# A change to a kernel

A Trainium2 kernel in raw Bass. Each change is traced through the code before it is run; then its result is given, and at the end why.

## The inputs

From the reference program:

~~~python
kernel_name = 'mk_flamingo_gated_d2_seqx_r4_22df6d'
~~~

The reference program's inputs, by name, type and shape:

~~~text
x: float32 [4, 512, 512]
ctx_2048: float32 [4, 1601, 512]
mask_BxS2_bk0: bool [4, 1601]
g_xattn: float32 [2]
g_ffn: float32 [2]
L0_ffn_w_up: float32 [1024, 512]
L0_ffn_w_down: float32 [512, 1024]
L1_ffn_weight1: bfloat16 [1408, 512]
L1_ffn_weight2: bfloat16 [1408, 512]
L1_ffn_weight3: bfloat16 [512, 1408]
~~~

## The kernel

This version passes the check below. Parts that the changes do not touch are left out, as marked.

~~~python
from contextlib import ExitStack
import numpy as np
import concourse.bass as bass
from concourse import mybir
F32 = mybir.dt.float32
BF16 = mybir.dt.bfloat16
F16 = mybir.dt.float16
F32R = mybir.dt.float32r
U8 = mybir.dt.uint8
ALU = mybir.AluOpType
ACT = mybir.ActivationFunctionType
AX = mybir.AxisListType
P = 128
B, S, D = 4, 512, 512
M = 1601
ST = S // P
DC = D // P
MC = (M + P - 1) // P
ML = M - (MC - 1) * P
# ... lines 20 to 23 left out
    def __init__(self, eng, sem, i=0, per=0):
        self.eng, self.sem, self.i, self.per, self.n = eng, sem, i, per, 0
# ... lines 26 to 49 left out
def cross_attention_0(nc, shared, x_dram, ctx_dram, ctxT_dram, mask_dram, raw_dram, weights_dram, bit_raw_dram, bit_dram):
    X, ident, gates = shared["X"], shared["ident"], shared["gates"]
    with ExitStack() as stack:
        def sb(name, shape, dt=F32):
            return stack.enter_context(nc.sbuf_tensor(name, shape, dt))
        def ps(name, shape):
            return stack.enter_context(nc.psum_tensor(name, shape, F32))
        def sem(name):
            return stack.enter_context(nc.semaphore(name))
        PIECE = (M + 3) // 4
        MP = 4 * PIECE
        SCALE = float(D) ** -0.5
        K = B * ST
# ... lines 63 to 196 left out
        for step in range(K + 1):
# ... lines 198 to 208 left out
        def _(sp):
            def load_x(b, loaded):
                sp.dma_start(X[:, b * ST:(b + 1) * ST, :], x_dram[b].rearrange("(t p) d -> p t d", p=P)).then_inc(loaded, 16)
            def load_transposed(b):
                if b > 0:
                    sp.wait_ge(ctx_topped, b)
                for n in range(4):
                    if b > 0:
                        sp.wait_ge(ctxT_free, (b - 1) * 4 + n + 1)
                    cols = slice(n * PIECE, min(M, (n + 1) * PIECE))
                    sp.dma_start(CT[:, :, cols], ctxT_dram[b, :, cols].rearrange("(c p) m -> p c m", p=P)).then_inc(ctxT_loaded[n], 16)
            def load_context(b):
                for q, (c0, c1) in enumerate(GROUPS):
                    if b > 0:
                        sp.wait_ge(ctx_free, (b - 1) * 4 + q + 1)
                    if c1 < MC:
                        src = ctx_dram[b, c0 * P:c1 * P, :].rearrange("(c p) d -> p c d", p=P)
                        sp.dma_start(C[:, c0:c1, :], src).then_inc(ctx_loaded[q], 16)
# ... lines 227 to 266 left out
            for k in range(3):
                sp.wait_ge(weight_ready, (k + 1) * (N // 3))
                sp.dma_start(weights_dram[k].rearrange("(t p) d -> p t d", p=P),
                             by_tensor(k).rearrange("p (t d) -> p t d", t=row_tiles[k])).then_inc(shared["weights_stored"], 16)
            sp.wait_ge(shared["weights_stored"], 48)
        @block.gpsimd
        def _(pool):
# ... lines 274 to 294 left out
            def scale(n):
# ... lines 296 to 314 left out
        def _(dve):
# ... lines 316 to 396 left out
            def bit_scales():
# ... lines 398 to 402 left out
                nc.vector.reciprocal(bit_recip[:], shared["bit_scales"][:]).then_inc(bit_scales_ready, 1)
# ... lines 404 to 411 left out
                steps, scales = Steps(dve, ctx_scale_steps), shared["ctx_scales"]
# ... lines 413 to 425 left out
            dve.wait_ge(shared["ident_ready"], 1)
# ... lines 427 to 434 left out
            dve.wait_ge(shared["gates_ready"], 1)
# ... lines 436 to 468 left out
            dve.wait_ge(out_added, K)
        @block.scalar
        def _(act):
            def normalized(b):
# ... lines 473 to 475 left out
                for t in range(ST):
                    nc.scalar.activation(xn[:, t, :], X[:, b * ST + t, :], ACT.Identity, bias=nshift[:, t:t + 1],
                                         scale=rstd[:, t:t + 1]).then_inc(xn_ready, 1)
            def turned_x(b, t):
                u = units["x", b, t]
                act.wait_ge(tp_full, u + 1)
                nc.scalar.copy(xnT[:, :, t * P:(t + 1) * P], TP[u % 2][:].rearrange("p (c k) -> p c k", c=DC)).then_inc(tp_copied, 1)
            def turned_prob(k, n):
# ... lines 484 to 487 left out
                if n < 3:
                    nc.scalar.copy(probT[:, 4 * n:4 * n + 4, :], TP[u % 2][:].rearrange("p (c k) -> p c k", c=4)).then_inc(tp_copied, 1)
                else:
                    nc.scalar.copy(probT[0:ML, MC - 1, :], TP[u % 2][0:ML, 0:P]).then_inc(tp_copied, 1)
            def load_bits(m):
                k, n = bits[m % len(bits)]
                if k == 0:
                    src, dst = bit_raw_dram[0][n * P:(n + 1) * P, :], bit[m % 2][:]
                else:
                    c = BIT_COLS // D
                    src = bit_raw_dram[1][c * n * P:c * (n + 1) * P, :].rearrange("(c p) d -> p c d", p=P)
                    dst = bit[m % 2][:].rearrange("p (c d) -> p c d", d=D)
                act.dma_start(dst, src).then_inc(bit_loaded[m % 2], 16)
            def store_bits(m):
                k, n = bits[m]
                act.wait_ge(bit_done, m + 1)
                if k == 0:
                    dst, src = bit_dram[0][n * P:(n + 1) * P, :], bit_out[m % 2][:]
                else:
                    c = BIT_COLS // D
                    dst = bit_dram[1][c * n * P:c * (n + 1) * P, :].rearrange("(c p) d -> p c d", p=P)
                    src = bit_out[m % 2][:].rearrange("p (c d) -> p c d", d=D)
                act.dma_start(dst, src).then_inc(bit_stored[m % 2], 16)
# ... lines 511 to 513 left out
            def scale_bits(m):
# ... lines 515 to 517 left out
                nc.scalar.activation(bit[m % 2][:], bit[m % 2][:], ACT.Identity, bias=magic[:], scale=bit_recip[:, k:k + 1]).then_inc(bit_scaled, 1)
# ... lines 519 to 563 left out
        def _(pe):
            pe.wait_ge(shared["ident_ready"], 1)
# ... lines 566 to 576 left out
            def scores(k, n):
                b, t = k // ST, k % ST
                cols = slice(n * PIECE, (n + 1) * PIECE)
# ... lines 580 to 606 left out
            def read_out(k):
# ... lines 608 to 610 left out
                for q, (c0, c1) in enumerate(GROUPS):
# ... lines 612 to 624 left out
            for k in range(K + 1):
                if k < K and k % ST == 0:
                    for t in range(ST):
                        turn_x(k // ST, t)
                for n in range(4):
                    if k < K:
                        scores(k, n)
                    if k > 0:
# ... lines 633 to 639 stand in the diff
            return stack.enter_context(nc.sbuf_tensor(name, shape, dt))
        def ps(name, shape):
            return stack.enter_context(nc.psum_tensor(name, shape, F32))
        def sem(name):
            return stack.enter_context(nc.semaphore(name))
        wuT_dram, wdT_dram = bit_dram
        I = wuT_dram.shape[1]
        IC = I // P
        LEVELS = 1
        SPAN = IC >> LEVELS
# ... lines 650 to 656 left out
        had = sb("b_had", [P, DC, D], F16)
# ... lines 658 to 667 left out
        xp = [sb(f"b_x{n}", [P, ST, DC, P], F16) for n in ("hi", "lo")]
        gp = [sb(f"b_g{n}", [P, ST, IC, P], F16) for n in ("hi", "lo")]
        qm = [sb(f"b_qm{j}", [P, I]) for j in range(2)]
        qx = sb("b_qx", [P, ST, D], BF16)
        qh = sb("b_qh", [P, ST, I], BF16)
        xqT = sb("b_xqT", [P, ST, DC, P], BF16)
# ... lines 674 to 679 stand in the diff
        arec = sb("b_arec", [P, Q])
        qs = sb("b_qs", [P, Q])
        back = sb("b_back", [P, Q])
        grown = sb("b_grown", [P, Q])
        Y = [ps(f"b_y{j}", [P, I]) for j in range(2)]
        T = [ps(f"b_t{j}", [P, I]) for j in range(2)]
# ... lines 686 to 690 left out
        rstd_ready = sem("b_rstd_ready")
        xn_ready = sem("b_xn_ready")
        t_full = sem("b_t_full")
# ... lines 694 to 699 stand in the diff
        q_ready = sem("b_q_ready")
        relu_done = sem("b_relu_done")
        sq_ready = sem("b_sq_ready")
# ... lines 703 to 714 left out
        at = {u: i for i, u in enumerate(units)}
        quantized = {u: i for i, u in enumerate(u for u in units if u[0] in (0, 2))}
# ... lines 717 to 722 left out
        def _(sp):
            sp.dma_start(had[:], had_dram.rearrange("(c p) d -> p c d", p=P)).then_inc(had_loaded, 16)
            sp.dma_start(wuT[:], wuT_dram.rearrange("(c p) i -> p c i", p=P)).then_inc(wu_loaded, 16)
            sp.dma_start(wdT[:], wdT_dram.rearrange("(c p) d -> p c d", p=P)).then_inc(wd_loaded, 16)
            for stage, b, t in units:
                if stage in (1, 3):
# ... lines 729 to 731 left out
                    dst, src = (xqT, qx) if stage == 1 else (hqT, qh)
                    sp.dma_start_transpose(dst[:, t], src[:, t, :]).then_inc(turned[stage, t], 16)
        @block.gpsimd
        def _(pool):
# ... lines 736 to 745 left out
            def butterfly(src, dst, half):
# ... lines 747 to 749 left out
                (lo, hi), (total, difference) = pairs(src), pairs(dst)
                steps.did(nc.gpsimd.tensor_tensor(total, lo, hi, ALU.add))
                return nc.gpsimd.tensor_tensor(difference, lo, hi, ALU.subtract)
            def transform(k):
                pool.wait_ge(sq_ready, k + 1)
                if k > 1:
                    pool.wait_ge(t_full, quantized[2, (k - 2) // ST, (k - 2) % ST] + 1)
# ... lines 757 to 768 stand in the diff
            qsteps = Steps(dve, q_steps)
            def layernorm(b):
                ln = Steps(dve, ln_steps, b, LN_STEPS)
# ... lines 772 to 778 left out
            def weight_scales():
                wscale = shared["bit_scales"]
                steps.did(nc.vector.tensor_scalar(qscale[:, 0:1], wscale[:, 0:1], float(D) ** -0.5 / QB, None, ALU.mult))
                dve.wait_ge(shared["gates_ready"], 1)
                steps.did(nc.vector.tensor_scalar(qscale[:, 1:2], wscale[:, 1:2], gates[:, 2:3], 1.0 / QB, ALU.mult, ALU.mult))
                steps.settle()
            def rest(u):
                n, (stage, b, t) = quantized[u], u
                dve.wait_ge(t_copied, n + 1)
                high, low = xp if stage == 0 else gp
                src = T[n % 2][:, 0:width(u)].rearrange("p (c k) -> p c k", k=P)
                nc.vector.tensor_tensor(low[:, t], src, high[:, t], ALU.subtract).then_inc(rest_ready, 1)
            def scale(u):
# ... lines 792 to 808 left out
            def quantize(u):
# ... lines 810 to 814 left out
                nc.vector.tensor_scalar(out[:, t, :], qm[n % 2][:, 0:width(u)], MAGIC, None, ALU.subtract).then_inc(q_ready, 1)
# ... lines 816 to 845 left out
        def _(act):
            def normalized(b):
# ... lines 848 to 850 left out
                for t in range(ST):
                    nc.scalar.activation(xn[:, t, :], X[:, b * ST + t, :], ACT.Identity, bias=nshift[:, t:t + 1],
                                         scale=rstd[:, t:t + 1]).then_inc(xn_ready, 1)
            def copy(u):
                i, (stage, b, t) = quantized[u], u
                act.wait_ge(t_full, i + 1)
                if b > 0:
                    act.wait_ge(y_full, at[stage, b - 1, t] + 1)
                dst, n = (xp[0], D) if stage == 0 else (gp[0], I)
                nc.scalar.copy(dst[:, t], T[i % 2][:, 0:n].rearrange("p (c k) -> p c k", k=P)).then_inc(t_copied, 1)
            def move(u):
# ... lines 862 to 867 left out
                nc.scalar.activation(qm[n % 2][:, 0:w], Y[i % 2][:, 0:w], ACT.Identity, bias=magic[:], scale=qs[:, n:n + 1]).then_inc(moved, 1)
            def rise(u):
                i, k = at[u], tile(u)
                act.wait_ge(y_full, i + 1)
                if k > 1:
                    act.wait_ge(g_ready, k - 1)
# ... lines 874 to 883 stand in the diff
                        move(u)
                    elif u[0] == 1:
# ... lines 886 to 891 stand in the diff
            def transposes(u):
                i, (stage, b, t) = quantized[u], u
                if i >= 2:
                    pe.wait_ge(rest_ready, i - 1)
                if stage == 0:
                    pe.wait_ge(xn_ready, tile(u) + 1)
                    src, n = xn[:, t, :], DC
                else:
                    pe.wait_ge(g_ready, tile(u) + 1)
                    src, n = gg[tile(u) % 2][:], IC
                for c in range(n):
                    last = nc.tensor.transpose(T[i % 2][:, c * P:(c + 1) * P], src[:, c * P:(c + 1) * P], ident[:])
                last.then_inc(t_full, 1)
            def products(u):
# ... lines 906 to 915 left out
                if stage == 0:
                    pe.wait_ge(rest_ready, quantized[u] + 1)
                    pe.wait_ge(had_loaded, 16)
                    for c in range(DC):
                        for part in range(2):
                            last = nc.tensor.matmul(y[:, 0:D], xp[part][:, t, c, :], had[:, c, :], start=c == 0 and part == 0, stop=c == DC - 1 and part == 1)
                elif stage == 1:
                    pe.wait_ge(wu_loaded, 16)
                    pe.wait_ge(turned[1, t], 16 * (b + 1))
                    for half in range(2):
                        cols = slice(half * D, (half + 1) * D)
                        for c in range(DC):
                            last = nc.tensor.matmul(y[:, cols], xqT[:, t, c, :], wuT[:, c, cols], start=c == 0, stop=c == DC - 1)
                elif stage == 2:
                    pe.wait_ge(rest_ready, quantized[u] + 1)
                    for s in range(IC // SPAN):
                        cols = slice(s * SPAN * P, (s + 1) * SPAN * P)
                        for c in range(SPAN):
                            for part in range(2):
                                last = nc.tensor.matmul(y[:, cols], gp[part][:, t, s * SPAN + c, :], had[:, c, 0:SPAN * P],
                                                        start=c == 0 and part == 0, stop=c == SPAN - 1 and part == 1)
# ... lines 937 to 941 left out
                last.then_inc(y_full, 1)
            for i in range(len(units) + LAG):
                if i < len(units) and units[i][0] in (0, 2):
# ... lines 945 to 953 stand in the diff
        def ps(name, shape):
            return stack.enter_context(nc.psum_tensor(name, shape, F32))
        def sem(name):
            return stack.enter_context(nc.semaphore(name))
# ... lines 958 to 964 stand in the diff
        KA = KM + 1
        ONES = 2.0 ** 9
        RING = 4
        POOLED = [0, 1, 2, 3, 5, 6, 8, 9]
        NP = len(POOLED)
        EXPS, CHUNKS = H * MC, MC
        SUMMED = [c for c in range(MC) if c not in POOLED]
        TURN = 4
# ... lines 973 to 980 stand in the diff
        qrest = sb("c_qrest", [P, D], F16)
        QZ = [sb(f"c_qdiag{j}", [P, H, D], F16) for j in range(2)]
        K = [sb(f"c_keys{j}", [KA, H, MK], F16) for j in range(2)]
        Q = [sb(f"c_queries{j}", [KA, H, D], F16) for j in range(2)]
        VT = [sb(f"c_VT{j}", [P, MC, P]) for j in range(2)]
        prob = [sb(f"c_prob{j}", [P, H, D]) for j in range(RING)]
        psum4 = sb("c_prob_sum", [P, H, D])
        ones32 = sb("c_ones", [P, CH])
# ... lines 989 to 996 left out
        piece_max = [sb(f"c_piece_max{j}", [P, H * TB, 2]) for j in range(2)]
        nmax = sb("c_nmax", [P, TB, H])
        nrow = sb("c_nrow", [H, D], F16)
# ... lines 1000 to 1005 left out
        k_loaded = [sem(f"c_k_loaded{j}") for j in range(2)]
        v_loaded = [sem(f"c_v_loaded{j}") for j in range(2)]
        consts_ready = sem("c_consts_ready")
# ... lines 1009 to 1018 stand in the diff
        unit_read = sem("c_unit_read")
        nmax_ready = sem("c_nmax_ready")
        nrow_ready = sem("c_nrow_ready")
# ... lines 1022 to 1028 left out
        rden_ready = sem("c_rden_ready")
        out_taken = sem("c_out_taken")
        gain_ready = sem("c_gain_ready")
# ... lines 1032 to 1038 stand in the diff
                eng.wait_ge(signal, value)
        def every_slot(eng, slot):
            slot(-1, TURN - 1, False, True, True, True)
            for j in range(TURN):
                slot(j, j, True, True, True, True)
            with eng.Fori(1, G // TURN - 1) as i:
                for j in range(TURN):
                    slot(i * TURN + j, j, True, True, True, True)
            for j in range(TURN):
                g = G - TURN + j
                slot(g, j, True, g < G - 1, g < G - 2, g < G - 3)
        def turn(n, j):
            return n * 8 + 16 - 8 * j
        def place(n, k):
            if isinstance(n, int) and n < 2:
                return n * UNITS + k
            return n * UNITS + k - 1 + (k >= ROWS_AT)
        def rows_place(n):
            if isinstance(n, int) and n in (0, G - 1):
                return place(n, PAIRS - 1) + 1
            return n * UNITS + UNITS + ROWS_AT - 1
        def unit_stream(g, j, main, nxt, more):
            n = g + 1
            if not nxt:
                return []
            first = range(AHEAD, PAIRS) if not isinstance(n, int) or n > 1 else range(PAIRS)
            stream = [("pair", n, j + 1, k) for k in first]
            if more and main:
                stream += [("pair", g + 2, j + 2, k) for k in range(ROWS_AT)]
            stream += [("rows", n, j + 1, None)]
            if more and main:
                stream += [("pair", g + 2, j + 2, k) for k in range(ROWS_AT, AHEAD)]
            return stream
        def bank(unit):
            what, n, j, k = unit
            if not isinstance(n, int):
                n = j + 2 * TURN
            return (rows_place(n) if what == "rows" else place(n, k)) % 2
        block = stack.enter_context(nc.Block())
# ... lines 1078 to 1084 stand in the diff
                sp.dma_start(VT[j][0:ML, MC - 1, :], src[:, (MC - 1) * P:M, :].rearrange("o p k -> p (o k)")).then_inc(v_loaded[j], 16)
            def load_diagonal(n, j):
                sp.wait_ge(qhigh_ready, n + 1)
                if not isinstance(n, int) or n > 1:
                    sp.wait_ge(unit_full, FULL0 + place(n - 2, PAIRS - 1) + 1)
                for h in range(H):
                    head = slice(h * CH, (h + 1) * CH)
                    sp.dma_start(QZ[j][head, h, :], qhigh[j][head, :]).then_inc(diag_loaded, 16)
            load_keys(0, 0)
            load_keys(1, 1)
            sp.wait_ge(consts_ready, 3)
            load_diagonal(0, 0)
            sp.wait_ge(consts_ready, 4)
            def slot(g, j, main, nxt, more, later):
# ... lines 1099 to 1120 stand in the diff
                    for h in range(H):
                        sp.dma_start(Q[o][KM:KA, h, :], nrow[h:h + 1, :]).then_inc(nrow_loaded, 16)
            every_slot(sp, slot)
            for k in range(3):
                sp.dma_start_transpose(shared["turned_weights"][k][:], weights_dram[k]).then_inc(shared["turned_loaded"][k], 16)
        @block.gpsimd
        def _(pool):
# ... lines 1128 to 1130 left out
            def normalize(n):
                pool.wait_ge(var_ready, n + 1)
                wait(pool, xn_ready, n)
# ... lines 1134 to 1138 left out
            def rest_of_q(n, j):
                pool.wait_ge(qhigh_ready, n + 1)
                wait(pool, stacked, n * STACKS)
                nc.gpsimd.tensor_tensor(qrest[:], xn[:], qhigh[j][:], ALU.subtract).then_inc(qrest_ready, 1)
# ... lines 1143 to 1149 left out
            def add_up(g, j, i):
                c = POOLED[i]
                if i == 1:
                    wait(pool, den_done, g)
                else:
                    pool.wait_ge(sums_taken, g * NP + i)
                pool.wait_ge(exp_done, EXPS0 + g * EXPS + H * (c + 1))
# ... lines 1157 to 1186 left out
            pool.wait_ge(x_added, G)
        @block.vector
        def _(dve):
            dve.sem_inc(unit_read, UNITS0)
            def moments_begun(n):
                x = X[:, bass.ds(n, 1), :].rearrange("p o d -> p (o d)")
                wait(dve, rstd_ready, 3 * n)
# ... lines 1194 to 1204 left out
            def maximum(unit):
                what, n, j, k = unit
                dve.wait_ge(unit_full, FULL0 + place(n, k) + 1)
                nc.vector.tensor_reduce(piece_max[j % 2][:, k // 2, k % 2:k % 2 + 1], U[bank(unit)][:, :, 0:PIECE], axis=AX.XY, op=ALU.max).then_inc(unit_read, 1)
                if k == PAIRS - 1:
# ... lines 1210 to 1219 stand in the diff
                dve.wait_ge(unit_full, FULL0 + rows_place(n) + 1)
                nc.vector.tensor_scalar(nrow[:], U[bank(unit)][0:H, 0, :], 1.0 / ONES, None, ALU.mult).then_inc(unit_read, 1)
                dve.wait_ge(unit_read, UNITS0 + rows_place(n) + 1)
                dve.sem_inc(nrow_ready, 1)
            def finish(g, i):
                cols = slice(i * D // PARTS, (i + 1) * D // PARTS)
                if i == 0:
                    dve.wait_ge(den_done, g + 1)
                    wait(dve, gain_ready, g)
# ... lines 1229 to 1235 stand in the diff
                if before and not stream:
                    for i in range(PARTS):
                        finish(g - 1, i)
                for u, unit in enumerate(stream):
                    if before and 3 <= u < 3 + PARTS:
                        finish(g - 1, u - 3)
                    if later and unit[2:] == (j + 2, 0):
                        moments_begun(g + 3)
                        dve.wait_ge(stat_steps, 2 * (g + 3) + 1)
                    if unit[0] == "rows":
                        keep_rows(unit)
                    else:
                        maximum(unit)
                    if later and unit[2:] == (j + 2, 0):
# ... lines 1250 to 1259 stand in the diff
                finish(G - 1, i)
            dve.wait_ge(rden_ready, PARTS * G)
# ... lines 1262 to 1273 stand in the diff
                wait(act, qrest_ready, n)
                nc.scalar.activation(xn[:], x, ACT.Identity, bias=nshift[:], scale=rstd[:]).then_inc(xn_ready, 1)
                act.wait_ge(xn_ready, n + 1)
                if not isinstance(n, int) or n > 1:
                    act.wait_ge(stacked, (n - 1) * STACKS)
                    act.wait_ge(diag_loaded, (n - 1) * DIAGS)
                nc.scalar.copy(qhigh[j][:], xn[:]).then_inc(qhigh_ready, 1)
            def take_out(g):
                act.wait_ge(out_done, g + 1)
                wait(act, x_added, g)
                nc.scalar.activation(taken[:], O[:], ACT.Copy, scale=gates[:, 1:2]).then_inc(out_taken, 1)
            def exponentials(g, j, c):
                w = P if c < MC - 1 else ML
                for h in range(H):
                    if c == 1 and h == 0 and (not isinstance(g, int) or g > 0):
                        take_out(g - 1)
                    act.wait_ge(scores_ready, SCORES0 + g * EXPS + H * c + h + 1)
                    if h == 0:
                        act.wait_ge(pv_done, PV0 + g * CHUNKS + c - RING + 1)
                        if c >= RING and c - RING in POOLED:
                            act.wait_ge(sums_taken, g * NP + POOLED.index(c - RING) + 1)
                        elif c < RING and c - RING + MC in POOLED:
# ... lines 1296 to 1314 stand in the diff
            take_out(G - 1)
        @block.tensor
        def _(pe):
            pe.sem_inc(pv_done, PV0)
            pe.sem_inc(scores_ready, SCORES0)
            pe.sem_inc(unit_full, FULL0)
            pe.wait_ge(shared["ident_ready"], 1)
            def pair(unit):
                what, n, j, k = unit
# ... lines 1324 to 1330 stand in the diff
                    last = nc.tensor.matmul(U[bank(unit)][:, e, 0:PIECE], QZ[o][:, h, t * P:(t + 1) * P], khigh[o][:, at:at + PIECE], start=True, stop=True)
                last.then_inc(unit_full, 1)
            def rows(unit):
                n = unit[1]
                pe.wait_ge(nmax_ready, n + 1)
                pe.wait_ge(unit_read, rows_place(n) + 1)
                for t in range(TB):
                    last = nc.tensor.transpose(U[bank(unit)][0:H, 0, t * P:(t + 1) * P], nmax[:, t, :], ident[:])
                last.then_inc(unit_full, 1)
            def score(g, j, c, h):
                w, p = P if c < MC - 1 else ML + 1, j % 2
                if c == 0 and h == 0:
                    pe.wait_ge(stacked, (g + 1) * STACKS)
                    pe.wait_ge(nrow_loaded, (g + 1) * ROWS)
                pe.wait_ge(exp_done, g * EXPS + H * c + h + 1)
                nc.tensor.matmul(STp[h % 2][0:w, :], K[p][:, h, c * P:c * P + w], Q[p][:, h, :], start=True, stop=True).then_inc(scores_ready, 1)
            WHOLE = 2
            def columns(half):
                return slice(0, D) if half == WHOLE else slice(half * D // 2, (half + 1) * D // 2)
            def out(g, j, c, half):
                w, cols = P if c < MC - 1 else ML, columns(half)
                if c == 0:
                    pe.wait_ge(v_loaded[j % 2], 2 * turn(g, j % 2))
                    wait(pe, out_taken, g)
                if half != 1:
                    pe.wait_ge(exp_done, EXPS0 + g * EXPS + H * (c + 1))
# ... lines 1357 to 1364 left out
            def den(g, j, c, half):
                w, cols = P if c < MC - 1 else ML, columns(half)
                if c == SUMMED[0]:
                    wait(pe, rden_ready, PARTS * g)
# ... lines 1369 to 1373 left out
            def den_of_sum(g, half):
                cols = columns(half)
# ... lines 1376 to 1407 left out
            def slot(g, j, main, nxt, more, later):
# ... lines 1409 to 1418 left out
                HALF, PAIR = 0.53, 0.36
                weights = {gap: sum(HALF * (1 + (what != "last" and half == WHOLE)) for what, b, half in parts) for gap, parts in gaps.items()}
                per_gap = (sum(weights.values()) + PAIR * max(len(stream), UNITS)) / (H * MC)
                given, done = 0, 0.0
                def products(gap):
# ... lines 1424 to 1433 left out
                    while given < len(stream) and (done + PAIR / 2 <= upto or gap == 4 * MC + 3):
                        unit = stream[given]
# ... lines 1436 to 1453 left out
def ffn_1(nc, shared, weights_dram, out_dram):
    X, ident, ident_bf, gates = shared["X"], shared["ident"], shared["ident_bf"], shared["gates"]
    with ExitStack() as stack:
        def sb(name, shape, dt=F32):
            return stack.enter_context(nc.sbuf_tensor(name, shape, dt))
        def ps(name, shape):
            return stack.enter_context(nc.psum_tensor(name, shape, F32))
        def sem(name):
            return stack.enter_context(nc.semaphore(name))
# ... lines 1463 to 1487 left out
        unit_full = sem("d_unit_full")
# ... lines 1489 to 1520 left out
        def _(dve):
            dve.sem_inc(unit_read, 2)
            dve.sem_inc(x_added, ST)
            def layernorm(b):
# ... lines 1525 to 1530 left out
                for t in range(ST):
                    nc.vector.tensor_scalar(xn[:, bass.ds(t, 1), :], X[:, bass.ds(b * ST + t, 1), :], xmean[:, t:t + 1], rstd[:, t:t + 1],
                                            ALU.subtract, ALU.mult).then_inc(xn_ready, 1)
                steps.close()
            def rest_of_x(b):
                for t in range(ST):
                    n = b * UNITS + t
                    dve.wait_ge(act_done, n + 1)
                    cols = slice(t * P, (t + 1) * P)
                    nc.vector.tensor_tensor(xp[1][:, :, cols], U[slot(t)][:, 0, :].rearrange("p (c k) -> p c k", c=DC),
                                            xp[0][:, :, cols], ALU.subtract).then_inc(unit_read, 1)
            def hidden(b, f):
# ... lines 1543 to 1549 left out
                nc.vector.tensor_tensor(hp[1][:, f, :], hid[:], hp[0][:, f, :], ALU.subtract).then_inc(h_ready, 1)
# ... lines 1551 to 1576 left out
        def _(act):
            def high_of_x(b):
                for t in range(ST):
                    act.wait_ge(unit_full, b * UNITS + t + 1)
                    nc.scalar.copy(xp[0][:, :, t * P:(t + 1) * P], U[slot(t)][:, 0, :].rearrange("p (c k) -> p c k", c=DC)).then_inc(act_done, 1)
            high_of_x(0)
            def batch(b, more):
                for f in range(FC):
                    act.wait_ge(unit_full, b * UNITS + ST + f + 1)
# ... lines 1586 to 1590 left out
        def _(pe):
            pe.wait_ge(shared["ident_ready"], 1)
            def turn_x(b):
                for t in range(ST):
# ... lines 1595 to 1598 left out
                    last.then_inc(unit_full, 1)
            def up(b, f):
# ... lines 1601 to 1607 left out
                last.then_inc(unit_full, 1)
# ... lines 1609 to 1630 left out
def program(nc, x, ctx, mask, g_xattn, g_ffn, w_up, w_down, w1, w2, w3, had, ctxT, keys, values, out, stages="ABCD"):
    with ExitStack() as stack:
        X = stack.enter_context(nc.sbuf_tensor("x_resident", [P, B * ST, D], F32))
        ident = stack.enter_context(nc.sbuf_tensor("ident", [P, P], F32))
        ident_bf = stack.enter_context(nc.sbuf_tensor("ident_bf", [P, P], BF16))
        weight_stats = stack.enter_context(nc.sbuf_tensor("weight_stats", [P, 4], F32))
        weight_tops, bit_scales = weight_stats[:, 0:2], weight_stats[:, 2:4]
        ctx_scales = stack.enter_context(nc.sbuf_tensor("ctx_scales", [P, 4], F32))
        gates = stack.enter_context(nc.sbuf_tensor("gates", [P, 4], F32))
        graw = stack.enter_context(nc.sbuf_tensor("gates_raw", [P, 4], F32))
        def sem(name):
            return stack.enter_context(nc.semaphore(name))
        gates_loaded, gates_ready, ident_ready, id_steps, weights_stored = (
            sem(n) for n in ("gates_loaded", "gates_ready", "ident_ready", "ident_steps", "weights_stored"))
        shared = dict(X=X, ident=ident, ident_bf=ident_bf, gates=gates, gates_ready=gates_ready, ident_ready=ident_ready,
                      weights_stored=weights_stored, weight_tops=weight_tops, bit_scales=bit_scales, ctx_scales=ctx_scales)
        weights = [nc.dram_tensor(f"weights_back{k}", list(w.shape), BF16).ap() for k, w in enumerate((w1, w2, w3))]
        bit_weights = [nc.dram_tensor(f"bit_weights{k}", list(w.shape), BF16).ap() for k, w in enumerate((w_up, w_down))]
# ... lines 1649 to 1665 left out
                                                 pattern=[[-1, P]], channel_multiplier=1))
                steps.settle()
                pool.sem_inc(ident_ready, 1)
# ... lines 1669 to 1680 stand in the diff
    h = np.ones((1, 1), np.float32)
    while h.shape[0] < n:
        h = np.block([[h, h], [h, -h]])
# ... lines 1684 to 1686 left out
def kernel(**inputs):
# ... lines 1688 to 1697 left out
    laid_out["keys"] = np.ascontiguousarray(np.concatenate([groups, groups[:, :, M - 1:]], axis=2))
    laid_out["values"] = np.ascontiguousarray(groups.transpose(0, 2, 1))
    for name, a in laid_out.items():
        arrays[f"in_{name}"] = a
        args.append(nc.dram_tensor(f"in_{name}", a.shape, mybir.dt.from_np(a.dtype), kind="ExternalInput").ap())
    args.append(nc.dram_tensor("out_x", (B, S, D), F32, kind="ExternalOutput").ap())
# ... lines 1704 to 1706 left out
~~~

## The check

Each version is built for the chip and then run in the instruction-level simulator with its race detector on. The run must end, and the outputs must be finite and agree with the reference within bounds. A version can fail by a data race, a semaphore race, a deadlock, NaN or inf, wrong values, a read of memory that it has not written, or a refusal by the build. The simulator fills memory that was never written with NaN and refuses most reads of bytes that still belong to an earlier tile.

## Change 1, to the kernel above

~~~diff
--- before.py
+++ after.py
@@ -633,7 +633,7 @@
                         turn_prob(k - 1, n)
                 if k > 0:
                     read_out(k - 1)
-def ffn_0(nc, shared, bit_dram, had_dram):
+def ffn_0(nc, shared, bit_dram, had_dram, keys_dram, key_parts_dram):
     X, ident, ident_bf, gates = shared["X"], shared["ident"], shared["ident_bf"], shared["gates"]
     with ExitStack() as stack:
         def sb(name, shape, dt=F32):
@@ -674,6 +674,12 @@
         hqT = sb("b_hqT", [P, ST, IC, P], BF16)
         sq = [sb(f"b_sq{j}", [P, I]) for j in range(2)]
         gg = [sb(f"b_gg{j}", [P, I]) for j in range(2)]
+        G, MK = keys_dram.shape[0], keys_dram.shape[2]
+        KEYS_FROM, KEY_STEPS = 1, 4
+        key_scale = shared["ctx_scales"][:, 0:1]
+        kt = [sb(f"b_k{j}", [P, MK]) for j in range(2)]
+        khigh = [sb(f"b_khigh{j}", [P, MK], F16) for j in range(2)]
+        krest = [sb(f"b_krest{j}", [P, MK], F16) for j in range(2)]
         Q = 2 * B * ST
         amax = sb("b_amax", [P, Q])
         aclip = sb("b_aclip", [P, Q])
@@ -694,6 +700,11 @@
         t_copied = sem("b_t_copied")
         rest_ready = sem("b_rest_ready")
         turned = {(stage, t): sem(f"b_turned{stage}_{t}") for stage in (1, 3) for t in range(ST)}
+        k_loaded = [sem(f"b_k_loaded{j}") for j in range(2)]
+        k_scaled = sem("b_k_scaled")
+        khigh_ready = sem("b_khigh_ready")
+        krest_ready = sem("b_krest_ready")
+        k_stored = [sem(f"b_k_stored{j}") for j in range(2)]
         y_full = sem("b_y_full")
         scale_ready = sem("b_scale_ready")
         moved = sem("b_moved")
@@ -757,12 +768,21 @@
                 last = butterfly(sq[k % 2][:], gg[k % 2][:], D)
                 steps.settle()
                 last.then_inc(g_ready, 1)
+            def rest_of_keys(g):
+                pool.wait_ge(khigh_ready, 2 * g + 2)
+                if g > 1:
+                    pool.wait_ge(k_stored[g % 2], 32 * (g // 2))
+                nc.gpsimd.tensor_tensor(krest[g % 2][:], kt[g % 2][:], khigh[g % 2][:], ALU.subtract).then_inc(krest_ready, 1)
             normalize(0)
             for b in range(B):
                 if b + 1 < B:
                     normalize(b + 1)
                 for t in range(ST):
                     transform(b * ST + t)
+                    if b > 0 and t == 1:
+                        rest_of_keys(b * ST)
+                for g in range(b * ST + (b > 0), (b + 1) * ST):
+                    rest_of_keys(g)
         @block.vector
         def _(dve):
             steps = Steps(dve, dve_steps)
@@ -874,10 +894,36 @@
                 nc.scalar.activation(sq[k % 2][:], Y[i % 2][:], ACT.Relu, scale=SHRINK).then_inc(relu_done, 1)
                 act.wait_ge(relu_done, k + 1)
                 nc.scalar.square(sq[k % 2][:], sq[k % 2][:]).then_inc(sq_ready, 1)
+            def load_keys(g):
+                act.dma_start(kt[g % 2][:], keys_dram[g]).then_inc(k_loaded[g % 2], 16)
+            def store_keys(g):
+                act.wait_ge(krest_ready, g + 1)
+                for part, k in enumerate((khigh, krest)):
+                    act.dma_start(key_parts_dram[part][g], k[g % 2][:]).then_inc(k_stored[g % 2], 16)
+            def split_keys(g, step):
+                cols = slice(step % 2 * MK // 2, (step % 2 + 1) * MK // 2)
+                k, high = kt[g % 2][:, cols], khigh[g % 2][:, cols]
+                if step < 2:
+                    act.wait_ge(k_loaded[g % 2], 16 * (g // 2 + 1))
+                    nc.scalar.activation(k, k, ACT.Copy, scale=key_scale).then_inc(k_scaled, 1)
+                else:
+                    act.wait_ge(k_scaled, 2 * g + step - 1)
+                    if g > 1:
+                        act.wait_ge(k_stored[g % 2], 32 * (g // 2))
+                    nc.scalar.copy(high, k).then_inc(khigh_ready, 1)
+            load_keys(0)
+            load_keys(1)
             normalized(0)
             for i in range(len(units) + LAG):
                 if i < len(units) and units[i][0] in (0, 2):
                     copy(units[i])
+                g, step = divmod(i - KEYS_FROM, KEY_STEPS)
+                if step == 2 and 2 <= g + 1 < G + 1:
+                    store_keys(g - 1)
+                    if g + 1 < G:
+                        load_keys(g + 1)
+                if 0 <= g < G:
+                    split_keys(g, step)
                 if i >= LAG:
                     u = units[i - LAG]
                     if u[0] in (0, 2):
@@ -886,6 +932,9 @@
                         rise(u)
                     if u[0] == 1 and u[2] == 1 and u[1] + 1 < B:
                         normalized(u[1] + 1)
+            store_keys(G - 1)
+            for j in range(2):
+                act.wait_ge(k_stored[j], 32 * G // 2)
         @block.tensor
         def _(pe):
             pe.wait_ge(shared["ident_ready"], 1)
@@ -945,9 +994,9 @@
                     transposes(units[i])
                 if i >= LAG:
                     products(units[i - LAG])
-def cross_attention_1(nc, shared, keys_dram, values_dram, weights_dram):
+def cross_attention_1(nc, shared, key_parts_dram, values_dram, weights_dram):
     X, ident, gates = shared["X"], shared["ident"], shared["gates"]
-    key_scale, score_scale = shared["ctx_scales"][:, 0:1], shared["ctx_scales"][:, 1:2]
+    score_scale = shared["ctx_scales"][:, 1:2]
     with ExitStack() as stack:
         def sb(name, shape, dt=F32):
             return stack.enter_context(nc.sbuf_tensor(name, shape, dt))
@@ -958,7 +1007,7 @@
         H, CH = 4, 32
         G = B * ST
         TB = D // P
-        MK = keys_dram.shape[2]
+        MK = key_parts_dram[0].shape[2]
         PIECE = 402
         STARTS = [0, 400, 800, MK - PIECE]
         KM = 3 * CH
@@ -973,8 +1022,6 @@
         PAIRS = H * TB * 2
         UNITS = PAIRS + 1
         AHEAD, ROWS_AT = PAIRS // 2, 8
-        kt = [sb(f"c_k{j}", [P, MK]) for j in range(2)]
-        krest = [sb(f"c_krest{j}", [P, MK], F16) for j in range(2)]
         khigh = [sb(f"c_khigh{j}", [P, MK], F16) for j in range(2)]
         xn = sb("c_xn", [P, D])
         qhigh = [sb(f"c_qhigh{j}", [P, D], F16) for j in range(2)]
@@ -1009,10 +1056,8 @@
         var_ready = sem("c_var_ready")
         rstd_ready = sem("c_rstd_ready")
         xn_ready = sem("c_xn_ready")
-        khigh_ready = sem("c_khigh_ready")
         qhigh_ready = sem("c_qhigh_ready")
         qrest_ready = sem("c_qrest_ready")
-        krest_ready = sem("c_krest_ready")
         stacked = sem("c_stacked")
         diag_loaded = sem("c_diag_loaded")
         unit_full = sem("c_unit_full")
@@ -1032,7 +1077,7 @@
         x_added = sem("c_x_added")
         stat_steps = sem("c_stat_steps")
         PARTS = 4
-        STACKS, ROWS, DIAGS = 16 * H * 6, 16 * H, 16 * H
+        STACKS, ROWS, DIAGS = 16 * (H * 3 + 3), 16 * H, 16 * H
         EXPS0, PV0, UNITS0, FULL0, SCORES0 = 2, RING, 2, 1, 1
         def wait(eng, signal, value):
             if not isinstance(value, int) or value > 0:
@@ -1078,7 +1123,9 @@
         @block.sync
         def _(sp):
             def load_keys(n, j):
-                sp.dma_start(kt[j][:], keys_dram[bass.ds(n, 1), :, :].rearrange("o p s -> p (o s)")).then_inc(k_loaded[j], 16)
+                if not isinstance(n, int) or n > 1:
+                    sp.wait_ge(unit_full, FULL0 + place(n - 2, PAIRS - 1) + 1)
+                sp.dma_start(khigh[j][:], key_parts_dram[0][bass.ds(n, 1), :, :].rearrange("o p s -> p (o s)")).then_inc(k_loaded[j], 16)
             def load_values(n, j):
                 src = values_dram[bass.ds(n, 1), :, :]
                 sp.dma_start(VT[j][:, 0:MC - 1, :], src[:, 0:(MC - 1) * P, :].rearrange("o (c p) k -> p (o c) k", p=P)).then_inc(v_loaded[j], 16)
@@ -1099,22 +1146,21 @@
                 n, o = g + 1, (j + 1) % 2
                 if nxt:
                     sp.wait_ge(qrest_ready, n + 1)
-                    sp.wait_ge(krest_ready, n + 1)
                     if main:
                         sp.wait_ge(scores_ready, SCORES0 + g * EXPS)
-                    for h in range(H):
-                        head = slice(h * CH, (h + 1) * CH)
-                        for part, (k, q) in enumerate(((khigh[o], qhigh[o]), (krest[o], qhigh[o]), (khigh[o], qrest))):
-                            rows = slice(part * CH, (part + 1) * CH)
-                            sp.dma_start(Q[o][rows, h, :], q[head, :]).then_inc(stacked, 16)
-                            sp.dma_start(K[o][rows, h, :], k[head, :]).then_inc(stacked, 16)
+                    for part, (k, q) in enumerate(((0, qhigh[o]), (1, qhigh[o]), (0, qrest))):
+                        rows = slice(part * CH, (part + 1) * CH)
+                        for h in range(H):
+                            sp.dma_start(Q[o][rows, h, :], q[h * CH:(h + 1) * CH, :]).then_inc(stacked, 16)
+                        src = key_parts_dram[k][bass.ds(n, 1), :, :].rearrange("o (h c) m -> c (o h) m", h=H)
+                        sp.dma_start(K[o][rows, :, :], src).then_inc(stacked, 16)
                     if main:
                         sp.wait_ge(pv_done, PV0 + g * CHUNKS)
                     load_values(n, o)
                     sp.wait_ge(stacked, (n + 1) * STACKS)
-                if nxt and (not isinstance(n, int) or n + 2 < G):
-                    load_keys(n + 2, o)
                 if more:
+                    if main:
+                        load_keys(g + 2, j % 2)
                     load_diagonal(g + 2, j % 2)
                 if nxt:
                     sp.wait_ge(nrow_ready, n + 1)
@@ -1210,10 +1256,6 @@
                     dve.wait_ge(unit_read, UNITS0 + place(n, k) + 1)
                     nc.vector.tensor_reduce(nmax[:].rearrange("p t h -> p h t"), piece_max[j % 2][:].rearrange("p (h t) a -> p h t a", h=H), axis=AX.X,
                                             op=ALU.max, negate=True).then_inc(nmax_ready, 1)
-            def rest_of_k(n, j):
-                dve.wait_ge(khigh_ready, n + 1)
-                wait(dve, stacked, (n - 1) * STACKS)
-                nc.vector.scalar_tensor_tensor(krest[j][:], kt[j][:], key_scale, khigh[j][:], ALU.mult, ALU.subtract).then_inc(krest_ready, 1)
             def keep_rows(unit):
                 n = unit[1]
                 wait(dve, nrow_loaded, n * ROWS)
@@ -1229,7 +1271,6 @@
                 nc.vector.reciprocal(rden[:, cols], DEN[:, cols]).then_inc(rden_ready, 1)
             statistics(0)
             statistics(1)
-            rest_of_k(0, 0)
             def slot(g, j, main, nxt, more, later):
                 before = main and (not isinstance(g, int) or g > 0)
                 stream = unit_stream(g, j, main, nxt, more)
@@ -1250,10 +1291,7 @@
                         moments_joined(g + 3)
                     if later and unit[2:] == (j + 2, 2):
                         moments_done(g + 3)
-                    if main and more and unit[2:] == (j + 2, 6):
-                        rest_of_k(g + 2, j % 2)
                 if not main:
-                    rest_of_k(1, 1)
                     statistics(2)
             every_slot(dve, slot)
             for i in range(PARTS):
@@ -1262,12 +1300,6 @@
         @block.scalar
         def _(act):
             act.sem_inc(exp_done, EXPS0)
-            def split_keys(n, j):
-                act.wait_ge(k_loaded[j], turn(n, j))
-                if not isinstance(n, int) or n > 1:
-                    act.wait_ge(unit_full, FULL0 + place(n - 2, PAIRS - 1) + 1)
-                    act.wait_ge(stacked, (n - 1) * STACKS)
-                nc.scalar.activation(khigh[j][:], kt[j][:], ACT.Copy, scale=key_scale).then_inc(khigh_ready, 1)
             def split_queries(n, j):
                 act.wait_ge(rstd_ready, 3 * n + 3)
                 x = X[:, bass.ds(n, 1), :].rearrange("p o d -> p (o d)")
@@ -1296,19 +1328,15 @@
                             wait(act, sums_taken, (g - 1) * NP + POOLED.index(c - RING + MC) + 1)
                     nc.scalar.activation(prob[(j * MC + c) % RING][0:w, h, :], STp[h % 2][0:w, :], ACT.Exp, scale=score_scale[0:w]).then_inc(exp_done, 1)
             split_queries(0, 0)
-            split_keys(0, 0)
             def slot(g, j, main, nxt, more, later):
                 if not main:
                     split_queries(1, 1)
-                    split_keys(1, 1)
                     exponentials(0, 0, 0)
                     return
                 for c in range(1, MC):
                     exponentials(g, j, c)
                     if c == 1 and more:
                         split_queries(g + 2, j % 2)
-                    if c == 2 and more:
-                        split_keys(g + 2, j % 2)
                 if nxt:
                     exponentials(g + 1, j + 1, 0)
             every_slot(act, slot)
@@ -1324,7 +1352,7 @@
                 h, t, half, o = k // (2 * TB), k // 2 % TB, k % 2, j % 2
                 if k == 0:
                     pe.wait_ge(diag_loaded, (n + 1) * DIAGS)
-                    pe.wait_ge(khigh_ready, n + 1)
+                    pe.wait_ge(k_loaded[o], turn(n, o))
                 pe.wait_ge(unit_read, place(n, k) + 1)
                 for e in range(2):
                     at = STARTS[2 * half + e]
@@ -1669,12 +1697,13 @@
         if "A" in stages:
             cross_attention_0(nc, shared, x, ctx, ctxT, mask, (w1, w2, w3), weights, (w_up, w_down), bit_weights)
         if "B" in stages:
-            ffn_0(nc, shared, bit_weights, had)
+            key_parts = [nc.dram_tensor(f"key_parts{k}", list(keys.shape), F16).ap() for k in range(2)]
+            ffn_0(nc, shared, bit_weights, had, keys, key_parts)
         if "C" in stages:
             turned = [[P, DC, w.shape[0]] for w in weights[:2]] + [[P, weights[2].shape[1] // P, D]]
             shared["turned_weights"] = [stack.enter_context(nc.sbuf_tensor(f"turned_weights{k}", t, BF16)) for k, t in enumerate(turned)]
             shared["turned_loaded"] = [sem(f"turned_loaded{k}") for k in range(3)]
-            cross_attention_1(nc, shared, keys, values, weights)
+            cross_attention_1(nc, shared, key_parts, values, weights)
         if "D" in stages:
             ffn_1(nc, shared, weights, out)
 def hadamard(n):
~~~

### Trace

1. The diff, hunk by hunk.
- `ffn_0` takes `keys_dram, key_parts_dram`.
- New SBUF `b_k`, `b_khigh`, `b_krest`, two slots each, and constants `KEYS_FROM, KEY_STEPS = 1, 4`.
- New semaphores `k_loaded[2]`, `k_scaled`, `khigh_ready`, `krest_ready`, `k_stored[2]`.
- Pool gains `rest_of_keys`, placed after `transform` calls.
- ACT gains `load_keys`, `store_keys`, `split_keys`, calls in the unit loop, and a tail with waits on `k_stored`.
- `cross_attention_1` takes `key_parts_dram`, loses `c_k`, `c_krest`, `khigh_ready`, `krest_ready`; `STACKS` changes.
- SP's `load_keys` fills `khigh` directly; K stacking reads DRAM; the position of `load_keys` in `slot` moves.
- DVE loses `rest_of_k`, ACT loses its `split_keys`, PE `pair` waits on `k_loaded`.
- `program` makes two F16 DRAM tensors and passes them.

2. Sizes. MK is 1602 (M = 1601 plus the repeated last column). New bytes per partition: 2·6408 + 2·3204 + 2·3204 = 25632. With I = 1024 the printed large tiles plus X come to about 136000 bytes, so roughly 162000 of the 212992 or so usable. Some declarations are left out, but about 50 KiB remain. Stage C shrinks. No space problem appears.

3. Operands. The ACT halves are 801 elements; the fp16 half starts at byte 1602, a multiple of 2, which is legal in SBUF. The Pool `tensor_tensor` touches only SBUF. `key_scale` is `ctx_scales[:, 0:1]`, written by DVE in stage A's block, an earlier block. These are legal.

4. Do the slots of `kt` get overwritten early? `load_keys(g + 1)` follows `store_keys(g - 1)`, which waits `krest_ready >= g`. Pool's subtraction of group g-1 has then read `kt[(g-1)%2]`, and it itself waited `khigh_ready >= 2(g-1)+2`, which covers ACT's reads. Closed. `khigh` and `krest` are rewritten for g = 2 only after `k_stored[0] >= 32`, both stores of group 0. The next increments on that semaphore come after `krest_ready >= 3`, so no other DMA can fill the count. Closed by `pool.wait_ge(k_stored[g % 2], 32 * (g // 2))` and its ACT twin.

5. Scale and copy: step 0 and 1 write halves 0 and 1, giving `k_scaled` 2g+1 and 2g+2. Step 2 waits 2g+1, step 3 waits 2g+2. Correct. With 64 units, g = 15 step 3 falls at i = 64, inside the loop if LAG ≥ 1. The tail wait is 32·16//2 = 256 per slot, equal to eight groups of 32.

6. Question: does ACT's wait in `store_keys` ever stand in front of the ACT work that Pool needs? ACT loop by hand:
- i = 0: divmod(-1, 4) = (-1, 3), no key work.
- i = 1..4: g = 0, steps 0..3; `khigh_ready` reaches 2 after i = 4.
- i = 5, 6: g = 1, steps 0 and 1.
- i = 7: divmod(6, 4) = (1, 2). `2 <= g + 1` holds, so `store_keys(0)` issues `act.wait_ge(krest_ready, 1)`. This comes before the `if i >= LAG:` section of the same trip.

7. Who raises `krest_ready` to 1? Only Pool's `rest_of_keys(0)`. For b = 0 the inner call is barred by `if b > 0 and t == 1`, so the call comes from `for g in range(b * ST + (b > 0), (b + 1) * ST)` = range(0, 4), after the `for t in range(ST)` loop. Pool therefore completes `transform(0)` to `transform(3)` first. `transform(3)` begins with `pool.wait_ge(sq_ready, k + 1)`, which is `sq_ready >= 4`.

8. Who raises `sq_ready`? ACT's `rise`, once per stage-1 unit, called for `u = units[i - LAG]`. The list `units` is left out, so its exact order is unknown. A bound suffices: stage 1 for a tile multiplies `xqT`, which comes from quantizing that tile's stage 0, and PE walks the same list in order; stage 0 must precede stage 1 for each tile. Four stage-1 units then need at least eight units, so the fourth has index at least 7. Its `rise` runs at i ≥ 7 + LAG, and even with LAG = 0 it lies after `store_keys(0)` in trip 7.

9. Before the blocked wait, ACT has processed units with index at most 6 - LAG, so at most three rises; `sq_ready` is at most 3. ACT's queue is strictly in order: the Trainium skill's PSUM page calls the ScalarE queue strict FIFO, and the wait sits in ACT's own instruction stream. ACT waits on `krest_ready >= 1`, Pool on `sq_ready >= 4`, and the missing rise is behind ACT's wait. Could a preset of `sq_ready` in unseen lines break this? None is printed, and `transform(0)` needs count 1 to mean the first real square, so a preset would let it read `sq` unwritten. The cycle closes on itself.

10. Correction to step 5: its final counts hold only if trip 7 is passed, which step 9 denies.

11. Stage C, briefly. STACKS = 16·(12 + 3) = 240; per group 12 Q copies and 3 K copies are issued, matching. `(o h)` merges because o's stride is four times h's. The K rows 0:32, 32:64, 64:96 take high, rest, high, as before. `khigh[j]` reload waits for the unit stream of n-2. None of this is reached.

12. Weighing: the stage B cycle depends on no timing; it is met in the seventh trip of ACT's loop on every schedule. No race, bad operand or space refusal was found ahead of it. The forecast is a hang in `ffn_0`, with ACT in `store_keys(0)` and Pool at or before `transform(3)`.

Verdict before the run: it deadlocks (chance of passing: 4 in 100).

### Result

The version deadlocked.

~~~text
DeadlockException: Deadlock detected!
simulate(): machine quiescent with 27 timeline(s) still parked — deadlock:
  core 0 I-2371: parked on SemWait { wait: SyncWait { sync_type: semaphore, id: 194, ant_name: Some("b_q_ready"), wait_mode: sem_ge_imm, wait_value: Some(5), wait_reg: None }, receive_overhead_ns: 0 }
  core 0 I-2469: parked on SemWait { wait: SyncWait { sync_type: semaphore, id: 196, ant_name: Some("b_sq_ready"), wait_mode: sem_ge_imm, wait_value: Some(2), wait_reg: None }, receive_overhead_ns: 35 }
  core 0 I-2682: parked on SemWait { wait: SyncWait { sync_type: semaphore, id: 174, ant_name: Some("b_t_copied"), wait_mode: sem_ge_imm, wait_value: Some(5), wait_reg: None }, receive_overhead_ns: 7 }
[cut]
~~~

## Trying a fix

Steps 6 to 9 found this: Pool's parked wait, `b_sq_ready` at 2, is `transform(1)`, behind which sits `rest_of_keys(0)`, awaited by ACT's `store_keys(0)`. The cut message omits ACT's wait. Each batch's first subtraction must follow its first transform; the later batches' `t == 1` likely repeats the slip.

~~~diff
--- before.py
+++ after.py
@@ -780,7 +780,7 @@
                 for t in range(ST):
                     transform(b * ST + t)
-                    if b > 0 and t == 1:
+                    if t == 0:
                         rest_of_keys(b * ST)
-                for g in range(b * ST + (b > 0), (b + 1) * ST):
+                for g in range(b * ST + 1, (b + 1) * ST):
                     rest_of_keys(g)
         @block.vector
~~~

`rest_of_keys(0)` now needs only the one square already made and the copies of trips 3 and 4, so `store_keys(0)` in trip 7 can pass. All 16 groups still run once, in order. The later groups of a batch still follow its last transform; with the unit order left out, a store reached before that transform's square could close a second cycle. Stage C is also unreached so far. The first risk looks small, since stores come four trips apart. Chance of passing: 80 in 100.

The patched version passed the check.

The run confirms the cause for group 0 and, not run on a chip, the patch cures the cycle with all 16 groups still split. "must follow its first transform" is false: `rest_of_keys(0)` could also precede `transform(0)`, since it needs only `khigh_ready` 2 from trip 4. That the later batches' `t == 1` was a slip is a guess at the left-out `units`.

## Why change 1 failed

An in-order stream must not wait on a value that its own later instructions feed; the rule comes from the code's waits. Before the change Activation had no wait on `krest_ready` in `ffn_0`, so no `rise` call stood behind a wait for the transform that it feeds.

A chip would hang too (not run): the Trainium skill, "Debugging Trainium Hangs", lists unsatisfiable semaphore waits as a cause.

The trace in hindsight. Steps 6 to 9 decided it and hold, save that Pool parked earlier than the `sq_ready >= 4` of step 9: the message has it at 2, in `transform(1)`. Step 12 is false where it says "the seventh trip of ACT's loop": i starts at 0, so i = 7 is the eighth trip. The bound of at most three rises stands, and the message narrows it to one. Step 2's "about 136000 bytes" rests partly on left-out declarations; the build got past space. Step 8 bounded the left-out `units` order instead of guessing it. Step 9's doubt about a preset of `sq_ready` is settled by the park. Step 11 named no second fault, and the patched version, which reaches stage C, passed.

To carry over. When new work is interleaved into two in-order engine streams, take the first trip separately and check that each new wait's producer does not sit behind a wait fed by later instructions of the waiting stream.
